# Stage order of the main loop: placement of the first layer's routing stages (top-k gap, weight) relative to the up-projection and expert stages

A Trainium2 kernel in raw Bass, reviewed for correctness before it was run.

## The reference

~~~python
import numpy as np
import jax
import jax.numpy as jnp
def _softmax(x, axis=-1):
    return jax.nn.softmax(x, axis=axis)
def _gelu(x):
    return jax.nn.gelu(x, approximate=True)
def _silu(x):
    return jax.nn.silu(x)
def _sigmoid(x):
    return jax.nn.sigmoid(x)
def _layernorm(x, axis=-1, eps=1e-05):
    m = jnp.mean(x, axis=axis, keepdims=True)
    v = jnp.var(x, axis=axis, keepdims=True)
    return (x - m) / jnp.sqrt(v + eps)
def _scatter_add(tgt, idx, src, axis=0):
    return tgt.at[idx].add(src)
def _segment_sum(src, seg, n):
    return jax.ops.segment_sum(src, seg, n)
kernel_name = 'mk_flamingo_gated_d2_seqx_r4_5016f5'
def setup_inputs(seed: int=0):
    np.random.seed(seed)
    _w = jnp.asarray
    def _rec_inputs():
        import jax
        import jax.numpy as jnp
        _rk = jax.random.key(seed)
        x = 7.22e-05 + 1 * jax.random.normal(jax.random.fold_in(_rk, 1), (8, 256, 512), jnp.float32)
        _lenS = 256 - jax.random.randint(jax.random.fold_in(_rk, 7), (8,), 0, max(1, 256 // 4) + 1, jnp.int32)
        _lenS2 = 256 - jax.random.randint(jax.random.fold_in(_rk, 8), (8,), 0, max(1, 256 // 4) + 1, jnp.int32)
        _ctx_2048P = jax.random.normal(jax.random.fold_in(_rk, 11), (8, 16, 512), jnp.float32)
        _ctx_2048c = jax.random.dirichlet(jax.random.fold_in(_rk, 511), 0.3 * jnp.ones((16,), jnp.float32), (8, 256))
        _ctx_2048t = jnp.einsum('bsk,bkd->bsd', _ctx_2048c, _ctx_2048P)
        _ctx_2048t = _ctx_2048t * jax.lax.rsqrt(jnp.mean(jnp.square(_ctx_2048t)) + 1e-12) * 0.953939
        ctx_2048 = 4.13588e-05 + 0.999923 * (_ctx_2048t + 0.3 * jax.random.normal(jax.random.fold_in(_rk, 611), (8, 256, 512), jnp.float32))
        _g = jax.random.normal(jax.random.fold_in(_rk, 9001), (2, 2), jnp.float32)
        _g = jnp.sign(_g) * jnp.maximum(jnp.abs(_g), 1.0) + (_g == 0) * 1.0
        g_xattn = _g[0]
        g_ffn = _g[1]
        return (x, ctx_2048, g_xattn, g_ffn)
    x, ctx_2048, g_xattn, g_ffn = _rec_inputs()
    def _L0_xattn_setup():
        import jax, jax.numpy as jnp
        import numpy as np
        B, S, DIM, HD = (4, 256, 512, 128)
        H = DIM // HD
        GN_EPS = 0.001
        def _decay_masks(n_heads, seq_len):
            gam = 1.0 - 2.0 ** (-5.0 - jnp.arange(n_heads, dtype=jnp.float32))
            idx = jnp.arange(seq_len, dtype=jnp.float32)
            expo = idx[None, :] - idx[:, None]
            D = jnp.where(expo[None, :, :] <= 0, gam[:, None, None] ** expo[None, :, :], 0.0)
            return D / jnp.sqrt(D.sum(axis=-1))[:, None, :]
        key = jax.random.key(seed)
        ks = jax.random.split(key, 8)
        x = jax.random.normal(ks[0], (B, S, DIM), dtype=jnp.float32)
        k = jax.random.normal(ks[1], (B, S, DIM), dtype=jnp.float32)
        v = jax.random.normal(ks[2], (B, S, DIM), dtype=jnp.float32)
        Wh = jax.random.normal(ks[3], (H, HD, HD), dtype=jnp.float32) / np.sqrt(HD)
        wg_w = jax.random.normal(ks[4], (DIM, DIM), dtype=jnp.float32) / np.sqrt(DIM)
        wo_w = jax.random.normal(ks[5], (DIM, DIM), dtype=jnp.float32) / np.sqrt(DIM)
        gn_gamma = jnp.ones((DIM,), dtype=jnp.float32)
        gn_beta = jnp.zeros((DIM,), dtype=jnp.float32)
        return {'x': x, 'k': k, 'v': v, 'Wh': Wh, 'wg_w': wg_w, 'wo_w': wo_w, 'gn_gamma': gn_gamma, 'gn_beta': gn_beta}
    _L0_xattn_all = _L0_xattn_setup()
    _L0_xattn_in = {k: v for k, v in _L0_xattn_all.items() if k in ('Wh', 'wg_w', 'wo_w', 'gn_gamma', 'gn_beta')}
    del _L0_xattn_all
    def _L0_ffn_setup():
        import jax, jax.numpy as jnp
        import numpy as np
        DIM = 512
        N_EXPERTS = 8
        TOP_K = 2
        key = jax.random.key(seed)
        ks = jax.random.split(key, 5)
        x = jax.random.normal(ks[0], (4, 1024, DIM), dtype=jnp.float32)
        W_up = jax.random.normal(ks[1], (DIM, DIM), dtype=jnp.float32) * (1.0 / np.sqrt(DIM))
        W_down = jax.random.normal(ks[2], (DIM, DIM), dtype=jnp.float32) * (1.0 / np.sqrt(DIM))
        W_gate = jax.random.normal(ks[3], (N_EXPERTS, DIM), dtype=jnp.float32) * (1.0 / np.sqrt(DIM))
        W_expert = jax.random.normal(ks[4], (DIM, DIM), dtype=jnp.float32) * (1.0 / np.sqrt(DIM))
        return {'x': x, 'W_up': W_up, 'W_down': W_down, 'W_gate': W_gate, 'W_expert': W_expert}
    _L0_ffn_all = _L0_ffn_setup()
    _L0_ffn_in = {k: v for k, v in _L0_ffn_all.items() if k in ('W_up', 'W_down', 'W_gate', 'W_expert')}
    del _L0_ffn_all
    def _L1_xattn_setup():
        import jax, jax.numpy as jnp
        import numpy as np
        N_HEAD = 8
        key = jax.random.key(seed)
        k1, k2, k3 = jax.random.split(key, 3)
        b, d, m = (4, 256, 512)
        c, n = (256, 512)
        q = jax.random.normal(k1, (b, d, m), dtype=jnp.float32)
        k = jax.random.normal(k2, (d // d * b, d, n), dtype=jnp.float32).reshape(b, d, n)
        v = jax.random.normal(k3, (b, c, n), dtype=jnp.float32)
        return {'q': q, 'k': k, 'v': v}
    _L1_xattn_all = _L1_xattn_setup()
    _L1_xattn_in = {k: v for k, v in _L1_xattn_all.items() if k in ()}
    del _L1_xattn_all
    def _L1_ffn_setup():
        import jax, jax.numpy as jnp
        import numpy as np
        TOPK = 6
        CAP = 256
        ROUTE_SCALE = 1.0
        key = jax.random.key(seed)
        k = jax.random.split(key, 6)
        B, T, C = (2, 512, 512)
        E, H, HS = (64, 64, 128)
        std = 0.01
        return {'x': jax.random.normal(k[0], (B, T, C), jnp.float32), 'w_gate': jax.random.normal(k[1], (C, E), jnp.float32) * std, 'w_shared_up': jax.random.normal(k[2], (C, 2 * HS), jnp.float32) * std, 'w_shared_down': jax.random.normal(k[3], (HS, C), jnp.float32) * std, 'w_up': jax.random.normal(k[4], (E, C, 2 * H), jnp.float32) * std, 'w_down': jax.random.normal(k[5], (E, H, C), jnp.float32) * std}
    _L1_ffn_all = _L1_ffn_setup()
    _L1_ffn_in = {k: v for k, v in _L1_ffn_all.items() if k in ('w_gate', 'w_shared_up', 'w_shared_down', 'w_up', 'w_down')}
    del _L1_ffn_all
    return {'x': x, 'ctx_2048': ctx_2048, 'g_xattn': g_xattn, 'g_ffn': g_ffn, 'L0_xattn_Wh': _L0_xattn_in['Wh'], 'L0_xattn_wg_w': _L0_xattn_in['wg_w'], 'L0_xattn_wo_w': _L0_xattn_in['wo_w'], 'L0_xattn_gn_gamma': _L0_xattn_in['gn_gamma'], 'L0_xattn_gn_beta': _L0_xattn_in['gn_beta'], 'L0_ffn_W_up': _L0_ffn_in['W_up'], 'L0_ffn_W_down': _L0_ffn_in['W_down'], 'L0_ffn_W_gate': _L0_ffn_in['W_gate'], 'L0_ffn_W_expert': _L0_ffn_in['W_expert'], 'L1_ffn_w_gate': _L1_ffn_in['w_gate'], 'L1_ffn_w_shared_up': _L1_ffn_in['w_shared_up'], 'L1_ffn_w_shared_down': _L1_ffn_in['w_shared_down'], 'L1_ffn_w_up': _L1_ffn_in['w_up'], 'L1_ffn_w_down': _L1_ffn_in['w_down']}
def reference(x, ctx_2048, g_xattn, g_ffn, L0_xattn_Wh, L0_xattn_wg_w, L0_xattn_wo_w, L0_xattn_gn_gamma, L0_xattn_gn_beta, L0_ffn_W_up, L0_ffn_W_down, L0_ffn_W_gate, L0_ffn_W_expert, L1_ffn_w_gate, L1_ffn_w_shared_up, L1_ffn_w_shared_down, L1_ffn_w_up, L1_ffn_w_down):
    import jax
    import jax.numpy as jnp
    def _L0_xattn_ref(x, k, v, Wh, wg_w, wo_w, gn_gamma, gn_beta):
        import jax, jax.numpy as jnp
        import numpy as np
        B, S, DIM, HD = (4, 256, 512, 128)
        H = DIM // HD
        GN_EPS = 0.001
        def _decay_masks(n_heads, seq_len):
            gam = 1.0 - 2.0 ** (-5.0 - jnp.arange(n_heads, dtype=jnp.float32))
            idx = jnp.arange(seq_len, dtype=jnp.float32)
            expo = idx[None, :] - idx[:, None]
            D = jnp.where(expo[None, :, :] <= 0, gam[:, None, None] ** expo[None, :, :], 0.0)
            return D / jnp.sqrt(D.sum(axis=-1))[:, None, :]
        b, s, dim = x.shape
        h, hd, _ = Wh.shape
        xh = x.reshape(b, s, h, hd)
        kh = k.reshape(b, s, h, hd)
        vh = v.reshape(b, s, h, hd)
        Q = jnp.einsum('bshd,hde->bshe', xh, Wh)
        K = jnp.einsum('bshd,hde->bshe', kh, Wh)
        V = jnp.einsum('bshd,hde->bshe', vh, Wh)
        scores = jnp.einsum('bshe,bthe->bhst', Q, K) / jnp.sqrt(jnp.float32(hd))
        Dn = _decay_masks(h, s)
        masked = scores * Dn[None, :, :, :]
        A = jnp.maximum(jnp.abs(masked.sum(axis=0)), 1.0)
        O = jnp.einsum('hst,bthe->bshe', A, V).reshape(b, s, dim)
        mu = O.mean(axis=-1, keepdims=True)
        var = O.var(axis=-1, keepdims=True)
        Y = (O - mu) / jnp.sqrt(var + GN_EPS) * gn_gamma + gn_beta
        W = jax.nn.relu(x @ wg_w)
        return W * Y @ wo_w
    def _L0_ffn_ref(x, W_up, W_down, W_gate, W_expert):
        import jax, jax.numpy as jnp
        import numpy as np
        DIM = 512
        N_EXPERTS = 8
        TOP_K = 2
        logits = jnp.einsum('bsd,ed->bse', x, W_gate)
        routing_weights, selected_experts = jax.lax.top_k(logits, TOP_K)
        shared_out = jnp.einsum('bsd,od->bso', jax.nn.relu(jnp.einsum('bsd,od->bso', x, W_up)), W_down)
        rw = jax.nn.softmax(routing_weights, axis=-1)
        expert_out = jnp.einsum('bsd,do->bso', x, W_expert)
        moe_out = jnp.sum(rw, axis=-1, keepdims=True) * expert_out
        return shared_out + moe_out
    def _L1_xattn_ref(q, k, v):
        import jax, jax.numpy as jnp
        import numpy as np
        N_HEAD = 8
        b, d, m = q.shape
        c = v.shape[1]
        h = N_HEAD
        qh = q.reshape(b * h, d // h, m)
        kh = k.reshape(b * h, d // h, -1)
        vh = v.reshape(b * h, c // h, -1)
        scale = 1.0 / jnp.sqrt(jnp.asarray(d // h, dtype=q.dtype))
        qk = jnp.einsum('bdm,bdn->bmn', qh, kh) * scale
        sm = jax.nn.softmax(qk, axis=-1)
        ret = jnp.einsum('bmn,bcn->bcm', sm, vh)
        return ret.reshape(b, c, m)
    def _L1_ffn_ref(x, w_gate, w_shared_up, w_shared_down, w_up, w_down):
        import jax, jax.numpy as jnp
        import numpy as np
        TOPK = 6
        CAP = 256
        ROUTE_SCALE = 1.0
        B, T, C = x.shape
        E = w_gate.shape[1]
        x_flat = x.reshape(-1, C)
        N = x_flat.shape[0]
        su = x_flat @ w_shared_up
        y_s, g_s = jnp.split(su, 2, axis=-1)
        shared = jax.nn.silu(g_s) * y_s @ w_shared_down
        scores = jax.nn.sigmoid(x_flat @ w_gate)
        _, topk_idx = jax.lax.top_k(scores, TOPK)
        w = jnp.take_along_axis(scores, topk_idx, axis=-1)
        w = w / w.sum(-1, keepdims=True) * ROUTE_SCALE
        flat_e = topk_idx.reshape(-1)
        oh = jax.nn.one_hot(flat_e, E, dtype=jnp.int32)
        pos = jnp.take_along_axis(jnp.cumsum(oh, axis=0), flat_e[:, None], axis=1)[:, 0] - 1
        valid = pos < CAP
        pos_c = jnp.where(valid, pos, CAP - 1)
        token_ids = jnp.repeat(jnp.arange(N), TOPK)
        x_disp = jnp.zeros((E, CAP, C), x.dtype).at[flat_e, pos].set(x_flat[token_ids], mode='drop')
        up = jnp.einsum('ecd,edh->ech', x_disp, w_up)
        g_r, v_r = jnp.split(up, 2, axis=-1)
        h_r = jax.nn.silu(g_r) * v_r
        out_r = jnp.einsum('ech,ehd->ecd', h_r, w_down)
        y_ts = out_r[flat_e, pos_c]
        y_ts = jnp.where(valid[:, None], y_ts, 0.0)
        routed = (y_ts.reshape(N, TOPK, C) * w[:, :, None]).sum(axis=1)
        return (shared + routed).reshape(B, T, C)
    x = x + jnp.tanh(g_xattn[0]) * _L0_xattn_ref(_layernorm(x, axis=-1), ctx_2048, ctx_2048, L0_xattn_Wh, L0_xattn_wg_w, L0_xattn_wo_w, L0_xattn_gn_gamma, L0_xattn_gn_beta)
    x = x + jnp.tanh(g_ffn[0]) * _L0_ffn_ref(_layernorm(x, axis=-1), L0_ffn_W_up, L0_ffn_W_down, L0_ffn_W_gate, L0_ffn_W_expert)
    x = x + jnp.tanh(g_xattn[1]) * _L1_xattn_ref(_layernorm(x, axis=-1), ctx_2048, ctx_2048)
    x = x + jnp.tanh(g_ffn[1]) * _L1_ffn_ref(_layernorm(x, axis=-1), L1_ffn_w_gate, L1_ffn_w_shared_up, L1_ffn_w_shared_down, L1_ffn_w_up, L1_ffn_w_down)
    return x
_drawn_inputs = setup_inputs
def setup_inputs(seed=0):
    import zlib
    import numpy as np
    out = dict(_drawn_inputs(seed))
    spreads = {'g_ffn': (-1.0, 0.6), 'L0_xattn_gn_gamma': (1.0, 0.2), 'L0_xattn_gn_beta': (0.0, 0.1)}
    factors = {'L0_ffn_W_gate': 8.0,
     'L1_ffn_w_gate': 8.0,
     'L1_ffn_w_shared_up': 8.0,
     'L1_ffn_w_shared_down': 8.0,
     'L1_ffn_w_up': 8.0,
     'L1_ffn_w_down': 8.0}
    for name, (base, spread) in spreads.items():
        noise = np.random.default_rng([zlib.crc32(name.encode()), seed]).standard_normal(out[name].shape)
        drawn = base * np.exp(spread * noise) if base else spread * noise
        out[name] = jnp.asarray(drawn.astype(out[name].dtype))
    for name, factor in factors.items():
        out[name] = (out[name] * factor).astype(out[name].dtype)
    return out
~~~

## The kernel before

This version read memory that it had not written, or went out of bounds:

~~~text
RuntimeError: Attempt to read data for sbuf tensor f_rw (id: 74) accessed memory that's uninitialized
~~~

Parts that the change does not touch are left out, as marked.

~~~python
from contextlib import ExitStack
import numpy as np
import concourse.bass as bass
from concourse import mybir
F32 = mybir.dt.float32
BF16 = mybir.dt.bfloat16
U32 = mybir.dt.uint32
ALU = mybir.AluOpType
ACT = mybir.ActivationFunctionType
AX = mybir.AxisListType
P = 128
NB, S, D = 8, 256, 512
T = S // P
NT = NB * T
KC = D // P
H0 = 4
HS = 8
HD = S // HS
G = 4
NG = HS // G
E0 = 8
E1, HE, TOPK, CAP = 64, 64, 6, 256
HT = CAP // P
SH = 128
GN_EPS, LN_EPS = 1e-3, 1e-5
SCALE1 = float(1.0 / np.sqrt(np.float32(HD)))
SKIP = 1.0e6
PAIRS = E1 // 2
# ... lines 29 to 36 left out
def build(nc, io, out):
    dram = lambda name, shape, dt=F32: nc.dram_tensor(name, shape, dt, kind="Internal").ap()
# ... lines 39 to 44 left out
    with ExitStack() as outer:
        def sem(name):
            return outer.enter_context(nc.semaphore(name))
        def sb(name, shape, dt=F32, ctx=outer):
            return ctx.enter_context(nc.sbuf_tensor(name, shape, dt))
# ... lines 50 to 61 left out
        with ExitStack() as mid:
# ... lines 63 to 73 left out
            AT = sb("AT", [P, T, H0, S], ctx=mid)
# ... lines 75 to 88 left out
def setup_and_scores(nc, io, outer, v):
# ... lines 90 to 92 left out
    with ExitStack() as ctx:
        sem = lambda n: outer.enter_context(nc.semaphore(n))
        sb = lambda n, s, d=F32: ctx.enter_context(nc.sbuf_tensor(n, s, d))
        ps = lambda n, s, d=F32: ctx.enter_context(nc.psum_tensor(n, s, d))
# ... lines 97 to 127 left out
        @block.sync
        def _(sp):
            def weights(*names):
                for name in names:
                    t = v[name]
                    ap = t[:, :, :] if len(t.shape) == 3 else t[:, :]
                    sp.dma_start(ap, io[name]).then_inc(weights_in, 16)
            def load_x(b, u):
                sp.dma_start(xin[u][:, :, :], io["x"][bass.ds(b, 1), :, :].rearrange("o (t p) d -> p (o t) d", p=P)).then_inc(x_in[u], 16)
            def load_ctx(b, u):
                sp.dma_start(cT[u][:, :, :], io["ctxT"][bass.ds(b, 1), :, :].rearrange("o p (k s) -> (o p) k s", k=KC)).then_inc(cT_in[u], 16)
            def store(i, b, u):
                sp.wait_ge(v_ok, at(i, u, 2))
                sp.dma_start(v_d[bass.ds(b, 1), :, :].rearrange("o p (t d) -> (o p) t d", t=T), val[u][:, :, :]).then_inc(stored[u], 16)
                sp.wait_ge(xT_ok, at(i, u))
                sp.dma_start(xnT_d[bass.ds(b, 1), :, :].rearrange("o p (k s) -> (o p) k s", k=KC), xnT[u][:, :, :]).then_inc(stored[u], 16)
            sp.dma_start(wh[:, :, :], io["wh"]).then_inc(wh_in, 16)
            sp.dma_start(whT[:, :, :], io["whT"]).then_inc(wh_in, 16)
            for u in range(2):
                load_x(u, u)
                load_ctx(u, u)
            sp.dma_start(gates[:, :], io["gates"]).then_inc(gates_in, 16)
            sp.dma_start(mask[:, :, :, :], io["mask"]).then_inc(mask_in, 16)
            weights("wg", "gamma", "beta", "wo", "wg0", "wupT")
            sp.wait_ge(pool_c, 1)
            sp.dma_start(ids_d.rearrange("(p n) o -> p (n o)", p=P), zids[:, :]).then_inc(ids_zeroed, 16)
            with sp.Fori(0, NB // 2 - 1) as i:
                for u in range(2):
                    sp.wait_ge(x_free, at(i, u))
                    load_x(i * 2 + (2 + u), u)
                    store(i, i * 2 + u, u)
                    sp.wait_ge(cT_free, at(i, u))
                    load_ctx(i * 2 + (2 + u), u)
            weights("wdnT", "wexp", "wg1", "wsu", "wsd")
            last = NB // 2 - 1
            for u in range(2):
                store(last, 2 * last + u, u)
            for u in range(2):
                sp.wait_ge(stored[u], 2 * 16 * (NB // 2))
            sp.wait_ge(weights_in, 16 * 11)
            sp.wait_ge(ids_zeroed, 16)
        @block.gpsimd
        def _(pool):
            g = nc.gpsimd
            g.memset(zids[:, :], 0).then_inc(pool_c, 1)
            g.memset(ident[:, :], 0.0).then_inc(pool_c, 1)
            g.memset(ident16[:, :], 0.0).then_inc(pool_c, 1)
            g.memset(before16[:, :], 1.0).then_inc(pool_c, 1)
            g.memset(ones32[:, :], 1.0)
            g.memset(ones16[:, :], 1.0)
            g.memset(mhalf[:, :], -0.5).then_inc(pool_c, 1)
            g.iota(iota_e[:, :], pattern=[[1, E1]], base=0, channel_multiplier=0, allow_small_or_imprecise_dtypes=True)
            g.iota(tok_f[:, :], pattern=[[0, 1]], base=0, channel_multiplier=1, allow_small_or_imprecise_dtypes=True)
            pool.wait_ge(pool_c, 5)
            for m in (ident, ident16):
                g.affine_select(out=m[:, :], in_=m[:, :], compare_op=ALU.not_equal, fill=1.0, base=0,
                                pattern=[[-1, P]], channel_multiplier=1).then_inc(pool_c, 1)
            g.affine_select(out=before16[:, :], in_=before16[:, :], compare_op=ALU.is_gt, fill=0.0, base=0,
                            pattern=[[1, P]], channel_multiplier=-1).then_inc(pool_c, 1)
            with pool.Fori(0, NB // 2) as i:
                for u in range(2):
                    pool.wait_ge(var_ok, at(i, u))
                    g.tensor_tensor(rstd[:, :], veps[:, :], mhalf[:, :], ALU.pow).then_inc(rstd_ok, 1)
        @block.scalar
        def _(act):
            act.preload_act_table(ACT.Exp)
            act.wait_ge(gates_in, 16)
            nc.scalar.activation(tg_x[:, :], gates[:, 0:2], ACT.Tanh).then_inc(tg_done, 1)
            nc.scalar.activation(tg_f[:, :], gates[:, 2:4], ACT.Tanh).then_inc(tg_done, 1)
            act.wait_ge(gram_mm, 1)
            nc.scalar.activation(gram[:, :, :], pX[:, 0:H0 * P].rearrange("p (h e) -> p h e", h=H0), ACT.Copy).then_inc(gram_ok, 1)
            A = nc.scalar.activation
            def turned(i, u, c):
                if not (isinstance(i, int) and 2 * i + c < 2):
                    act.wait_ge(stored[u], (i + c // 2) * 32)
                act.wait_ge(xT_mm, at(i, c, 3))
                A(xnT[u][:, :, :], pX[:, :].rearrange("p (k s) -> p k s", k=KC), ACT.Copy).then_inc(xT_ok, 1)
            def valued(i, u):
                act.wait_ge(v_mm, at(i, u))
                A(val[u][:, :, :], pY[:, :].rearrange("p (t d) -> p t d", t=T), ACT.Copy).then_inc(v_ok, 1)
            def queried(i, u):
                act.wait_ge(q_mm, at(i, u))
                A(qT[:, :, :], pX[:, :].rearrange("p (k s) -> p k s", k=KC), ACT.Copy).then_inc(q_ok, 1)
            turned(0, 0, 0)
            with act.Fori(0, NB // 2 - 1) as i:
                for u in range(2):
                    queried(i, u)
                    valued(i, u)
                    turned(i, 1 - u, u + 1)
            queried(NB // 2 - 1, 0)
            valued(NB // 2 - 1, 0)
            turned(NB // 2 - 1, 1, 1)
            queried(NB // 2 - 1, 1)
            valued(NB // 2 - 1, 1)
        @block.vector
        def _(dve):
            n = [0]
            def link(ins, sem_, base):
                n[0] += 1
                ins.then_inc(sem_, 1)
                hold(dve, sem_, base + n[0], passed)
            nc.vector.memset(zeros[:, :], 0.0).then_inc(zero_set, 1)
            PER = 3
            with dve.Fori(0, NB // 2) as i:
                for u in range(2):
                    n[0] = u * PER
                    base = i * (2 * PER)
                    dve.wait_ge(x_in[u], i * 16 + 16)
                    for t in range(T):
                        last = nc.vector.bn_stats(st[:, t, :], xin[u][:, t, :])
                    link(last, chain, base)
                    for t in range(T):
                        last = nc.vector.bn_aggr(mv[:, t, :], st[:, t, :])
                    link(last, chain, base)
                    nc.vector.tensor_scalar(veps[:, :], mv[:, :, 1], LN_EPS, None, ALU.add).then_inc(var_ok, 1)
                    dve.wait_ge(xT_mm, at(i, u))
                    dve.wait_ge(rstd_ok, at(i, u))
                    for t in range(T):
                        last = nc.vector.tensor_scalar(xn[u][:, t, :], xin[u][:, t, :], mv[:, t, 0:1], rstd[:, t:t + 1], ALU.subtract, ALU.mult)
                    link(last, chain, base)
                    assert n[0] == (u + 1) * PER
                    dve.sem_inc(xn_ok, 1)
                    dve.sem_inc(x_free, 1)
            nc.vector.memset(AT[:, 1, :, 0:P], 1.0)
            dve.wait_ge(mask_in, 16)
            dve.wait_ge(s_mm, 1)
            for j in range(2):
                nc.vector.tensor_tensor(AT[:, 0, 2 * j:2 * j + 2, :], pS[j][:, :].rearrange("p (h s) -> p h s", h=2),
                                        mask[:, 0, 2 * j:2 * j + 2, :], ALU.mult).then_inc(sc_chain, 1)
            nc.vector.tensor_tensor(AT[:, 1, :, P:S], pS[2][:, :].rearrange("p (h s) -> p h s", h=H0),
                                    mask[:, 1, :, P:S], ALU.mult).then_inc(sc_chain, 1)
            computed = [lambda t: t[:, 0, :, :], lambda t: t[:, 1, :, P:S]]
            for j, part in enumerate(computed):
                dve.wait_ge(sc_chain, 2 + j)
                nc.vector.scalar_tensor_tensor(out=part(mask), in0=part(AT), scalar=-1.0, in1=part(AT), op0=ALU.mult, op1=ALU.max).then_inc(at_done, 1)
            for j, part in enumerate(computed):
                dve.wait_ge(at_done, 1 + j)
                nc.vector.tensor_scalar(part(AT), part(mask), 1.0, None, ALU.max).then_inc(at_done, 1)
            dve.wait_ge(at_done, 4)
        @block.tensor
        def _(pe):
            mm = nc.tensor.matmul
            pe.sem_inc(v_ok, 1)
            pe.sem_inc(xT_mm, 2)
            pe.wait_ge(wh_in, 32)
            for h in range(H0):
                last = mm(pX[:, h * P:(h + 1) * P], whT[:, h, :], whT[:, h, :], start=True, stop=True)
            last.then_inc(gram_mm, 1)
            pe.wait_ge(zero_set, 1)
            for k in range(3):
                mm(pS[k][:, :], zeros[:, 0:P], zeros[:, :], start=True, stop=False, skip_group_check=True)
            pe.wait_ge(pool_c, 8)
            pe.wait_ge(gram_ok, 1)
            def turn(i, u, c):
                pe.wait_ge(xn_ok, at(i, c))
                for t in range(T):
                    for k in range(KC):
                        last = nc.tensor.transpose(pX[:, k * S + t * P:k * S + (t + 1) * P], xn[u][:, t, k * P:(k + 1) * P], ident[:, :])
                last.then_inc(xT_mm, 1)
            def values(i, u):
                pe.wait_ge(cT_in[u], i * 16 + 16)
                pe.wait_ge(v_ok, at(i, u))
                for t in range(T):
                    for h in range(H0):
                        last = mm(pY[:, t * D + h * P:t * D + (h + 1) * P], cT[u][:, h, t * P:(t + 1) * P], wh[:, h, :], start=True, stop=True)
                last.then_inc(v_mm, 1)
            def queries(i, u):
                pe.wait_ge(xT_ok, at(i, u))
                for h in range(H0):
                    last = mm(pX[:, h * S:(h + 1) * S], gram[:, h, :], xnT[u][:, h, :], start=True, stop=True)
                last.then_inc(q_mm, 1)
            def scores(i, u):
                for h in range(H0):
                    mm(pS[h // 2][:, (h % 2) * S:(h % 2 + 1) * S], cT[u][:, h, 0:P], qT[:, h, :], start=False, stop=False, skip_group_check=True)
                    last = mm(pS[2][:, h * P:(h + 1) * P], cT[u][:, h, P:S], qT[:, h, P:S], start=False, stop=False, skip_group_check=True)
                last.then_inc(cT_free, 1)
            turn(0, 0, 0)
            with pe.Fori(0, NB // 2 - 1) as i:
                for u in range(2):
                    queries(i, u)
                    values(i, u)
                    pe.wait_ge(q_ok, at(i, u))
                    turn(i, 1 - u, u + 1)
                    scores(i, u)
            last_pair = NB // 2 - 1
            queries(last_pair, 0)
            values(last_pair, 0)
            pe.wait_ge(q_ok, at(last_pair, 0))
            turn(last_pair, 1, 1)
            scores(last_pair, 0)
            queries(last_pair, 1)
            values(last_pair, 1)
            pe.wait_ge(q_ok, at(last_pair, 1))
            scores(last_pair, 1)
            for k in range(3):
                last = mm(pS[k][:, :], zeros[:, 0:P], zeros[:, :], start=False, stop=True, skip_group_check=True)
            last.then_inc(s_mm, 1)
ORDER = """
F.out0 F.out1 F.keys R.stats F.stats R.norm T.S0 F.norm R.turnA R.turnB T.S1 R.gates F.turnA F.turnB R.up T.S2 R.sigmoid F.gateA
T.S3 R.hot T.P0 F.gateB R.shared T.S4 T.M0 R.pos F.x1a T.Q0 F.x1b F.next F.stats2 T.S5 T.V0 R.down0 R.down1 R.slots T.Q1 F.norm2 F.turn2A
F.turn2B T.V1 T.Q1s R.places T.S6 F.logits F.upA T.Q2 F.upB F.best R.send0 T.V2 T.Q2s T.S7 F.expert0 F.weight T.P1 T.Q3 T.M1 F.expert1
R.send1 T.V3 T.Q4 F.down0 T.Z0 T.A0 T.add0 R.send2 T.Q5 F.down1 T.V4 F.stats3 R.send3 T.Q6 T.V5 T.Q5s F.norm3 T.Q7 T.V6 T.Q6s
T.V7 T.Z1 T.A1 T.add1
""".split()
NW = 3
NP = 4
RELEASES = {
    "F.out0": ("n_ok", 2, 1), "F.out1": ("n_ok", 2, 2), "F.turnA": ("yT_ok", 2, 1), "F.turnB": ("yT_ok", 2, 2),
    "F.gateA": ("zT_ok", 2, 1), "F.gateB": ("zT_ok", 2, 2), "F.x1a": ("x1_ok", 2, 1), "F.x1b": ("x1_ok", 2, 2),
    "F.turn2A": ("x2T_ok", 2, 1), "F.turn2B": ("x2T_ok", 2, 2), "F.logits": ("gap_ok", 1, 1),
    "F.upA": ("uT_ok", 2, 1), "F.upB": ("uT_ok", 2, 2), "F.expert0": ("e_ok", 2, 1), "F.expert1": ("e_ok", 2, 2),
    "F.down0": ("x2_ok", 2, 1), "F.down1": ("x2_ok", 2, 2),
    "T.M0": ("mrow_ok", 2, 1), "T.M1": ("mrow_ok", 2, 2), "T.Z0": ("sums_ok", 2, 1), "T.Z1": ("sums_ok", 2, 2),
    "R.turnA": ("x4T_ok", 2, 1), "R.turnB": ("x4T_ok", 2, 2), "R.gates": ("eg_ok", 1, 1), "R.up": ("shT_ok", 1, 1),
    "R.pos": ("pos_ok", 1, 1), "R.down0": ("acc_ok", 2, 1), "R.down1": ("acc_ok", 2, 2),
}
QUADS = {f"T.S{n}": ("mx_ok", 8, n + 1) for n in range(8)} | {f"T.Q{n}": ("exp_ok", 8, n + 1) for n in range(8)}
def schedule():
    lag = {"F": 0, "T": 1, "R": 2}
    return [(name, s - lag[name[0]]) for s in range(NB + 2) for name in ORDER if 0 <= s - lag[name[0]] < NB]
SCHEDULE = schedule()
def occupants(units, n):
    placed, order = {}, []
    for name, b in SCHEDULE:
        if name in units:
            before = None
            if len(order) >= n:
                old, c = order[-n]
                s, per, k = units[old]
                before = (s, per * c + k)
            placed[name, b] = (len(order) % n, before)
            order.append((name, b))
    return placed
WORK = occupants(RELEASES, NW)
QUAD = occupants(QUADS, 1)
def since(eng, s, n):
    if n > 0:
        eng.wait_ge(s, n)
def steps(stages):
    assert set(stages) <= set(ORDER), set(stages) - set(ORDER)
    for name, b in SCHEDULE:
        if name in stages:
            stages[name](b)
def main_loop(nc, io, outer, v):
    with ExitStack() as ctx:
        sem = lambda n: outer.enter_context(nc.semaphore(n))
        sb = lambda n, s, d=F32: ctx.enter_context(nc.sbuf_tensor(n, s, d))
        ps = lambda n, s, d=F32: ctx.enter_context(nc.psum_tensor(n, s, d))
        ident, ident16, ones32, ones16, before16 = (v[n] for n in "ident ident16 ones32 ones16 before16".split())
        mhalf, iota_e, tok_f, tg_x, tg_f, AT = (v[n] for n in "mhalf iota_e tok_f tg_x tg_f AT".split())
        wg, wo, wupT, wdnT, wexp, wg0, wg1, wsu, wsd = (v[n] for n in "wg wo wupT wdnT wexp wg0 wg1 wsu wsd".split())
        gamma, beta, slots_all, comb_all = (v[n] for n in "gamma beta slots_all comb_all".split())
        xnT_d, v_d, xn4_d, acc_d, ids_d = (v[n] for n in "xnT_d v_d xn4_d acc_d ids_d".split())
        two = lambda name, shape, dt=F32: [sb(f"{name}{u}", shape, dt) for u in range(2)]
        xin = sb("b_x", [P, T, D])
        xnT = sb("b_xnT", [P, KC, S])
        val = sb("b_val", [P, T, D])
        cT = two("b_cT", [P, KC, S])
        key = two("b_key", [P, T, D])
        qry = two("b_qry", [P, T, D])
        norm = sb("f_norm", [P, T, D])
        normT = sb("f_normT", [P, KC, S])
        hT = sb("f_hT", [P, KC, S])
        zT = sb("f_zT", [P, KC, S])
        xs = two("f_xs", [P, T, D])
        stF, mvF, vepsF, rstdF = sb("f_st", [P, T, 6]), sb("f_mv", [P, T, 2]), sb("f_veps", [P, T]), sb("f_rstd", [P, T])
        m8 = sb("f_m8", [P, T, 8])
        gap = sb("f_gap", [P, T, 1])
        egap = sb("f_egap", [P, T, 1])
        rw = sb("f_rw", [P, 3, T])
        probs = [sb(f"t_probs{k}", [P, G, D]) for k in range(NP)]
        psum0 = sb("t_psum", [P, G, D])
        rsum = sb("t_rsum", [P, D])
        rcol = sb("t_rcol", [P, D // HD])
        att = sb("t_att", [P, D])
        nmx = two("t_nmx", [P, KC, G])
        nmr = sb("t_nmr", [P, 2, KC, G])
        nmp = sb("t_nmp", [P, KC, G, HD], BF16)
        mrow = two("t_mrow", [P, D], BF16)
        acc = two("r_acc", [P, T, D])
        normR = sb("r_norm", [P, T, D])
        normRT = sb("r_normT", [P, KC, S])
        stR, mvR, vepsR, rstdR = sb("r_st", [P, T, 6]), sb("r_mv", [P, T, 2]), sb("r_veps", [P, T]), sb("r_rstd", [P, T])
        eg = sb("r_eg", [P, T, E1])
        score = sb("r_score", [P, T, E1])
        top = sb("r_top", [P, T, 8])
        topi = sb("r_topi", [P, T, 8], U32)
        topf = sb("r_topf", [P, T, TOPK])
        onehot = sb("r_onehot", [P, T, TOPK, E1], BF16)
        chosen = sb("r_chosen", [P, T, E1])
        chosen16 = sb("r_chosen16", [P, T, E1], BF16)
        cum = sb("r_cum", [P, E1])
        cum16 = sb("r_cum16", [P, T, E1], BF16)
        post = sb("r_post", [P, T, E1])
        ohp = sb("r_ohp", [P, T, TOPK, E1])
        pos = sb("r_pos", [P, T, TOPK])
        small = sb("r_small", [P, 6, T, TOPK])
        wsum = sb("r_wsum", [P, 2, T])
        addr = sb("r_addr", [P, T, TOPK], U32)
        tok = sb("r_tok", [P, T], U32)
        es = sb("r_es", [P, S])
        shT = sb("r_shT", [P, S])
        quad = ps("quad", [P, G, D])
        work = [ps(f"work{k}", [P, D]) for k in range(NW)]
        pV = ps("t_pV", [P, D])
        def bank(name, b):
            return work[WORK[name, b][0]]
        halves = lambda t: t[:, :].rearrange("p (k s) -> p k s", k=2)
        W = {}
        for name in (
                "o_mm", "nT_mm", "gate_mm", "x1_mm", "x2T_mm", "lg_mm", "up_mm", "ex_mm", "dn_mm",
                "s_mm", "mT_mm", "st_mm", "pv_mm", "z_mm",
                "x4T_mm", "gt_mm", "su_mm", "pos_mm", "sd_mm",
                "f_chain", "t_chain", "r_chain",
                "f_var", "f_rstd_ok", "n_ok", "zT_ok", "x1_ok", "x2n_ok", "gap_ok", "e_ok", "x2_ok", "q_ok",
                "mx_ok", "nmp_ok", "sum_ok", "sums_ok", "att_ok", "x3_ok",
                "r_var", "r_rstd_ok", "x4n_ok", "m_ok", "pos_ok", "route_ok", "shT_ok", "acc_ok",
                "yT_ok", "x2T_ok", "uT_ok", "egap_ok", "mrow_ok", "exp_ok", "kept_ok", "x4T_ok", "eg_ok", "es_ok",
                "zero_ok", "addr_free",
                "x_in", "xnT_in", "val_in", "cT_in0", "cT_in1", "key_in0", "key_in1", "x4st", "accst0", "accst1", "scat"):
            W[name] = sem("b_" + name)
        block = ctx.enter_context(nc.Block())
        @block.sync
        def _(sp):
            def load_front(b):
                sp.dma_start(val[:, :, :], v_d[b, :, :].rearrange("p (t d) -> p t d", t=T)).then_inc(W["val_in"], 16)
                sp.dma_start(xnT[:, :, :], xnT_d[b, :, :].rearrange("p (k s) -> p k s", k=KC)).then_inc(W["xnT_in"], 16)
                sp.dma_start(xin[:, :, :], io["x"][b, :, :].rearrange("(t p) d -> p t d", p=P)).then_inc(W["x_in"], 16)
            def f_keys(b):
                since(sp, W["st_mm"], 8 * (b - 1))
                sp.dma_start(key[b % 2][:, :, :], io["ctx"][b, :, :].rearrange("(t p) d -> p t d", p=P)).then_inc(W[f"key_in{b % 2}"], 16)
                since(sp, W["pv_mm"], 8 * (b - 1))
                sp.dma_start(cT[b % 2][:, :, :], io["ctxT"][b, :, :].rearrange("p (k s) -> p k s", k=KC)).then_inc(W[f"cT_in{b % 2}"], 16)
            def f_next(b):
                if b + 1 < NB:
                    sp.wait_ge(W["x1_ok"], 2 * b + 2)
                    load_front(b + 1)
            def r_rows(b):
                sp.wait_ge(W["x4n_ok"], b + 1)
                sp.dma_start(xn4_d[b * S:(b + 1) * S, :].rearrange("(t p) d -> p t d", p=P), normR[:, :, :]).then_inc(W["x4st"], 16)
            def r_acc(b):
                sp.wait_ge(W["acc_ok"], 2 * b + 2)
                sp.dma_start(acc_d[b * T:(b + 1) * T, :, :].rearrange("t p d -> p t d"), acc[b % 2][:, :, :]).then_inc(W[f"accst{b % 2}"], 16)
            load_front(0)
            steps({"F.keys": f_keys, "F.next": f_next, "R.norm": r_rows, "R.down1": r_acc})
            sp.wait_ge(W["x4st"], 16 * NB)
            for u in range(2):
                sp.wait_ge(W[f"accst{u}"], 16 * (NB // 2))
        @block.gpsimd
        def _(pool):
            g_ = nc.gpsimd
            g_.memset(nmp[:, :, :, :], 0.0).then_inc(W["zero_ok"], 1)
            g_.memset(cum[:, :], 0.0).then_inc(W["zero_ok"], 1)
            def f_rsqrt(k):
                def stage(b):
                    pool.wait_ge(W["f_var"], 3 * b + k)
                    g_.tensor_tensor(rstdF[:, :], vepsF[:, :], mhalf[:, :], ALU.pow).then_inc(W["f_rstd_ok"], 1)
                return stage
            def r_rsqrt(b):
                pool.wait_ge(W["r_var"], b + 1)
                g_.tensor_tensor(rstdR[:, :], vepsR[:, :], mhalf[:, :], ALU.pow).then_inc(W["r_rstd_ok"], 1)
            def sum_up(s):
                g, n = s // KC, s % KC
                def stage(b):
                    pool.wait_ge(W["exp_ok"], 8 * b + s + 1)
                    if n == 1:
                        since(pool, W["z_mm"], 2 * b + g)
                        first = probs[(s - 1) % NP]
                    else:
                        pool.wait_ge(W["sum_ok"], 4 * b + 2 * g + 1)
                        first = psum0
                    g_.tensor_tensor(psum0[:, :, :], first[:, :, :], probs[s % NP][:, :, :], ALU.add).then_inc(W["sum_ok"], 1)
                return stage
            def add(g):
                def stage(b):
                    pool.wait_ge(W["att_ok"], 2 * b + g + 1)
                    since(pool, W[f"accst{b % 2}"], 16 * (b // 2))
                    g_.tensor_tensor(acc[b % 2][:, g, :], xs[b % 2][:, g, :], att[:, :], ALU.add).then_inc(W["x3_ok"], 1)
                return stage
            def send(n):
                def stage(b):
                    if n == 0:
                        pool.wait_ge(W["route_ok"], b + 1)
                    per = T * TOPK // 4
                    for j in range(n * per, (n + 1) * per):
                        t, k = j // TOPK, j % TOPK
                        g_.indirect_dma_start(out=ids_d, out_offset=bass.IndirectOffsetOnAxis(ap=addr[:, t, k:k + 1], axis=0),
                                              in_=tok[:, t:t + 1], in_offset=None, bounds_check=P * P - 1,
                                              oob_is_err=False).then_inc(W["scat"], 16)
                    if n == 3:
                        pool.wait_ge(W["scat"], 16 * T * TOPK * (b + 1))
                        pool.sem_inc(W["addr_free"], 1)
                return stage
            steps({"R.stats": r_rsqrt, "F.stats": f_rsqrt(1), "F.stats2": f_rsqrt(2), "F.stats3": f_rsqrt(3),
                   "T.add0": add(0), "T.add1": add(1), "T.Q1s": sum_up(1), "T.Q2s": sum_up(2), "T.Q5s": sum_up(5), "T.Q6s": sum_up(6),
                   "R.send0": send(0), "R.send1": send(1), "R.send2": send(2), "R.send3": send(3)})
        @block.scalar
        def _(act):
            A = nc.scalar.activation
            act.preload_act_table(ACT.Exp)
            def f_affine(half):
# ... lines 529 to 580 left out
            def r_up(b):
                act.wait_ge(W["su_mm"], b + 1)
                A(es[:, :], bank("R.up", b)[:, S:2 * S], ACT.Exp, scale=-1.0).then_inc(W["es_ok"], 1)
            stages = {"F.turnA": f_affine(0), "F.turnB": f_affine(1), "F.turn2A": f_turn2(0), "F.turn2B": f_turn2(1), "F.best": f_best,
                      "F.upA": f_up(0), "F.upB": f_up(1), "T.M0": rows_of(0), "T.M1": rows_of(1), "T.V3": keep(0), "T.V7": keep(1),
                      "R.turnA": r_turn(0), "R.turnB": r_turn(1), "R.gates": r_gates, "R.up": r_up}
            for s in range(NG * KC):
# ... lines 588 to 590 left out
        def _(dve):
            V = nc.vector
# ... lines 593 to 640 left out
            def f_best(b):
                dve.wait_ge(W["lg_mm"], b + 1)
                p = bank("F.logits", b)
                for t in range(T):
                    ins = V.max(m8[:, t, :], p[:, t * E0:(t + 1) * E0])
# ... lines 646 to 773 left out
            def r_places(b):
# ... lines 775 to 792 left out
                dve.sem_inc(W["route_ok"], 1)
            stages = {"F.stats": f_stats, "F.norm": f_norm, "F.stats2": f_stats2, "F.norm2": f_norm2, "F.best": f_best, "F.weight": f_weight,
                      "F.stats3": f_stats3, "F.norm3": f_norm3, "T.P0": parts(0), "T.P1": parts(1), "T.A0": attended(0), "T.A1": attended(1),
                      "R.stats": r_stats, "R.norm": r_norm, "R.shared": r_shared, "R.sigmoid": r_sigmoid, "R.hot": r_hot,
                      "R.slots": r_slots, "R.places": r_places}
            for t in range(T):
                stages[f"F.gate{'AB'[t]}"] = f_gate(t)
# ... lines 800 to 807 left out
        def _(pe):
# ... lines 809 to 866 left out
            def f_logits(b):
                pe.wait_ge(W["x2T_ok"], 2 * b + 2)
                dst = open_bank("F.logits", b)
                for t in range(T):
                    ins = by_rows(dst[:, t * E0:(t + 1) * E0], normT, wg0, t)
# ... lines 872 to 962 left out
            def r_down(t):
# ... lines 964 to 966 left out
                return stage
            stages = {"F.logits": f_logits, "T.M0": rows_of(0), "T.M1": rows_of(1), "T.Z0": sums(0), "T.Z1": sums(1),
                      "R.gates": r_gates, "R.up": r_up, "R.pos": r_pos}
            for t in range(T):
# ... lines 971 to 986 left out
def experts(nc, io, out, outer, v):
    with ExitStack() as ctx:
        sem = lambda n: outer.enter_context(nc.semaphore(n))
        sb = lambda n, s, d=F32: ctx.enter_context(nc.sbuf_tensor(n, s, d))
        ps = lambda n, s, d=F32: ctx.enter_context(nc.psum_tensor(n, s, d))
        ident, slots_all, comb_all = v["ident"], v["slots_all"], v["comb_all"]
        ids_d, xn4_d, eout_d, acc_d = v["ids_d"], v["xn4_d"], v["eout_d"], v["acc_d"]
        TP = 2 * HT
# ... lines 995 to 1004 left out
        CB = 4
# ... lines 1006 to 1108 left out
        def _(act):
            A = nc.scalar.activation
# ... lines 1111 to 1126 left out
        def _(dve):
            V = nc.vector
# ... lines 1129 to 1193 left out
_SHAPE = (NB, S, D)
# ... lines 1195 to 1197 left out
def kernel(x, ctx_2048, g_xattn, g_ffn, L0_xattn_Wh, L0_xattn_wg_w, L0_xattn_wo_w, L0_xattn_gn_gamma,
# ... lines 1199 to 1205 left out
    arrays = {
# ... lines 1207 to 1209 left out
        "gates": c(np.concatenate([np.tile(a(g_xattn)[None, :], (P, 1)), np.tile(a(g_ffn)[None, :], (P, 1))], axis=1)),
# ... lines 1211 to 1228 left out
    io = {n: nc.dram_tensor("in_" + n, t.shape, F32, kind="ExternalInput").ap() for n, t in arrays.items()}
    out = nc.dram_tensor("out", _SHAPE, F32, kind="ExternalOutput").ap()
# ... lines 1231 to 1234 left out
~~~

## The change

The main loop is unrolled in Python, and every engine walks the one list `ORDER`, running the stages it owns. The change moves `F.best` ahead of `F.upB`, so that ScalarE computes the routing exponential sooner. It also moves `F.weight` ahead of `F.expert0`, so that the routing weight in `f_rw` exists before the expert output is scaled by it. The bank rotation and the stage bodies stay as they are.

~~~diff
--- before.py
+++ after.py
@@ -324,9 +324,9 @@
             last.then_inc(s_mm, 1)
 ORDER = """
 F.out0 F.out1 F.keys R.stats F.stats R.norm T.S0 F.norm R.turnA R.turnB T.S1 R.gates F.turnA F.turnB R.up T.S2 R.sigmoid F.gateA
 T.S3 R.hot T.P0 F.gateB R.shared T.S4 T.M0 R.pos F.x1a T.Q0 F.x1b F.next F.stats2 T.S5 T.V0 R.down0 R.down1 R.slots T.Q1 F.norm2 F.turn2A
-F.turn2B T.V1 T.Q1s R.places T.S6 F.logits F.upA T.Q2 F.upB F.best R.send0 T.V2 T.Q2s T.S7 F.expert0 F.weight T.P1 T.Q3 T.M1 F.expert1
+F.turn2B T.V1 T.Q1s R.places T.S6 F.logits F.upA T.Q2 F.best F.upB R.send0 T.V2 T.Q2s T.S7 F.weight F.expert0 T.P1 T.Q3 T.M1 F.expert1
 R.send1 T.V3 T.Q4 F.down0 T.Z0 T.A0 T.add0 R.send2 T.Q5 F.down1 T.V4 F.stats3 R.send3 T.Q6 T.V5 T.Q5s F.norm3 T.Q7 T.V6 T.Q6s
 T.V7 T.Z1 T.A1 T.add1
 """.split()
 NW = 3
~~~

## The check

The check is the build for the chip, then a run in the instruction-level simulator with its race detector on. The run must end, and the outputs must be finite and agree with the reference within bounds. The ways it can end:

A. it passes
B. a data race: two accesses to the same memory (SBUF, PSUM or DRAM) that nothing orders, a PSUM bank conflict among them
C. a semaphore race: a wait that different increments can meet, or an increment or clear that is not ordered with a wait and can change what the wait sees
D. deadlock or hang: instructions wait on each other for ever, whether the build finds the cycle, the simulator stops, or the run times out
E. NaN or inf turns up in an output or on the way
F. wrong values: finite, but they differ from the reference by more than the check allows
G. a read of memory that was never written or still holds another tile's data, or an access out of bounds
H. the build refuses the kernel: no space, an operand or instruction that the hardware rules do not allow, or a check of the builder such as low-precision accumulation
I. the chip stops the program with an error

## The review, before the run

**The earlier fault.** `rw` (`f_rw`) is written by VectorE's `F.weight`. By the semaphore names and the visible stage tables, the expert results are drained on VectorE under `e_ok`, since ScalarE's table has no `F.expert` entry. The old order ran `F.expert0` before `F.weight` on this in-order queue, so batch 0 read unwritten bytes. With `T.S7 F.weight F.expert0 T.P1 ... F.expert1`, both expert halves follow the write in every batch. This matches the error message.

**Which queues change.** TensorE's visible table has neither `F.best` nor `F.weight`, so its program is unchanged. SyncE and GpSimd own none of the four moved names. ScalarE now runs `F.upA, T.Q2, F.best, F.upB`. VectorE swaps only `F.weight` and `F.expert0`, because `F.upB` is drained on ScalarE (`uT_ok`).

**PSUM banks.** `WORK = occupants(RELEASES, NW)` places only names in `RELEASES`. Neither `F.best` nor `F.weight` is there, and the order of the others is intact. The sequence is still `F.turn2A F.turn2B F.logits F.upA F.upB F.expert0 T.M1 F.expert1`. With three banks:
- `F.expert0` reuses the `F.logits` bank after `gap_ok >= b+1`.
- `T.M1` reuses the `F.upA` bank after `uT_ok >= 2b+1`.
- `F.expert1` reuses the `F.upB` bank after `uT_ok >= 2b+2`.

Each count comes from a stage earlier in `ORDER`. `QUAD` is untouched.

**Deadlock.**
- ScalarE's `F.best` needs the gap from VectorE's `F.best`, which waits `lg_mm >= b+1` from `F.logits`. Nothing before it on VectorE needs `F.upB`.
- TensorE's `F.upB` needs the `F.turn2B` bank (`x2T_ok`), drained earlier on ScalarE.
- `T.S7` needs the quad released by `T.Q2`, which ScalarE still runs before `F.best`.
- VectorE's `F.weight` needs `egap_ok` from ScalarE's `F.best`, now even earlier.
- `F.expert0` then needs TensorE's `F.expert0`, which does not depend on `F.weight`.

No wait points to a later stage.

**Reuse across batches.** `gap`, `egap`, `m8` and `rw` are single buffers. ScalarE overwrites `egap` only after the next batch's gap, which VectorE issues after this batch's `F.weight`. `rw` is rewritten long after `F.expert1`, with the `F.down` and `F.stats3` stages between. The swap shortens neither distance harmfully.

**Stages the old run did not reach (T lag 1, R lag 2).**
- `sum_ok` rises 4 per batch. `sum_up` waits `4b+1` and `4b+3` for its own partial sums.
- `z_mm >= 2b+g` protects `psum0`, and `T.Z0` precedes `T.Q5s`.
- Scatter makes 12 DMAs, 192 counts per batch. The only wait on `scat` is for the full `16 * T * TOPK * (b + 1)`, then `addr_free` rises.
- `acc[b%2]` waits `16*(b//2)` stores. R of batch b-2 runs one step before T of batch b.
- `key` waits `st_mm >= 8(b-1)`, which covers T of batch b-2, its previous reader. `cT` does the same through `pv_mm`.

**Least trusted place.** The VectorE bodies of `F.weight` and `F.expert`, and the `f_chain` bookkeeping, are not shown. If chain thresholds were fixed per stage rather than counted as the Python unrolls, swapping two VectorE stages would shift them. A wait could then pass early or hang. The setup code's `link` increments a Python counter, and an unrolled loop makes a running count natural.

A second open point is whether `F.weight` waits for its last write before `F.expert0` reads it as a per-partition scalar. The two are now adjacent on VectorE. The Trainium skill's "VectorE: DVE Perf Modes" says the pipeline drain does not make such a same-engine read safe without a wait. The `link` convention suggests the wait is there.

**Numerics, shapes and space.** These are unchanged. The pair of softmax weights sums to one.

Chances: A 0.68, B 0.08, C 0.02, D 0.06, E 0.01, F 0.06, G 0.06, H 0.02, I 0.01.

Forecast: A.

## The result

The version deadlocked.

~~~text
DeadlockException: Deadlock detected!
simulate(): machine quiescent with 16 timeline(s) still parked — deadlock:
  core 0 I-1203: parked on SemWait { wait: SyncWait { sync_type: semaphore, id: 143, ant_name: Some("b_st_mm"), wait_mode: sem_ge_imm, wait_value: Some(10), wait_reg: None }, receive_overhead_ns: 8 }
  core 0 I-1205: parked on DeviceAcquire { device: Engine { engine: Activation, component: WAIT_STAGE }, role: OTHER, parts: DeviceParts { mask: 65535, mode: 0 } }
  core 0 I-1207: parked on DeviceAcquire { device: Engine { engine: Activation, component: WAIT_STAGE }, role: OTHER, parts: DeviceParts { mask: 65535, mode: 0 } }
  core 0 I-1209: parked on DeviceAcquire { device: Engine { engine: Activation, component: WAIT_STAGE }, role: OTHER, parts: DeviceParts { mask: 65535, mode: 0 } }
  core 0 I-1212: parked on DeviceAcquire { device: Engine { engine: Activation, component: WAIT_STAGE }, role: OTHER, parts: DeviceParts { mask: 65535, mode: 0 } }
  core 0 I-1958: parked on SemWait { wait: SyncWait { sync_type: semaphore, id: 150, ant_name: Some("b_sd_mm"), wait_mode: sem_ge_imm, wait_value: Some(1), wait_reg: None }, receive_overhead_ns: 7 }
  core 0 I-1960: parked on DeviceAcquire { device: Engine { engine: DVE, component: WAIT_STAGE }, role: OTHER, parts: DeviceParts { mask: 65535, mode: 0 } }
  core 0 I-1962: parked on DeviceAcquire { device: Engine { engine: DVE, component: WAIT_STAGE }, role: OTHER, parts: DeviceParts { mask: 65535, mode: 0 } }
  core 0 I-1964: parked on DeviceAcquire { device: Engine { engine: DVE, component: WAIT_STAGE }, role: OTHER, parts: DeviceParts { mask: 65535, mode: 0 } }
  core 0 I-4021: parked on DeviceAcquire { device: Engine { engine: PE, component: WAIT_STAGE }, role: OTHER, parts: DeviceParts { mask: 65535, mode: 0 } }
  core 0 I-4021: parked on SemWait { wait: SyncWait { sync_type: semaphore, id: 174, ant_name: Some("b_pos_ok"), wait_mode: sem_ge_imm, wait_value: Some(1), wait_reg: None }, receive_overhead_ns: 29 }
  core 0 I-4023: parked on DeviceAcquire { device: Engine { engine: PE, component: WAIT_STAGE }, role: OTHER, parts: DeviceParts { mask: 65535, mode: 0 } }
  core 0 I-525: parked on SemWait { wait: SyncWait { sync_type: semaphore, id: 177, ant_name: Some("b_acc_ok"), wait_mode: sem_ge_imm, wait_value: Some(2), wait_reg: None }, receive_overhead_ns: 0 }
  core 0 I-631: parked on SemWait { wait: SyncWait { sync_type: semaphore, id: 183, ant_name: Some("b_exp_ok"), wait_mode: sem_ge_imm, wait_value: Some(10), wait_reg: None }, receive_overhead_ns: 8 }
  Core 0: PE waits for DVE, DVE waits for PE.
[cut]
~~~

## The repair

A later version passed the same check. Against the failing version:

~~~diff
--- before.py
+++ after.py
@@ -318,19 +318,19 @@
             queries(last_pair, 1)
             values(last_pair, 1)
             pe.wait_ge(q_ok, at(last_pair, 1))
             scores(last_pair, 1)
             for k in range(3):
                 last = mm(pS[k][:, :], zeros[:, 0:P], zeros[:, :], start=False, stop=True, skip_group_check=True)
             last.then_inc(s_mm, 1)
 ORDER = """
 F.out0 F.out1 F.keys R.stats F.stats R.norm T.S0 F.norm R.turnA R.turnB T.S1 R.gates F.turnA F.turnB R.up T.S2 R.sigmoid F.gateA
-T.S3 R.hot T.P0 F.gateB R.shared T.S4 T.M0 R.pos F.x1a T.Q0 F.x1b F.next F.stats2 T.S5 T.V0 R.down0 R.down1 R.slots T.Q1 F.norm2 F.turn2A
+T.S3 R.hot T.P0 F.gateB R.shared T.S4 T.M0 R.pos F.x1a T.Q0 F.x1b F.next F.stats2 T.S5 R.slots T.V0 R.down0 R.down1 T.Q1 F.norm2 F.turn2A
 F.turn2B T.V1 T.Q1s R.places T.S6 F.logits F.upA T.Q2 F.best F.upB R.send0 T.V2 T.Q2s T.S7 F.weight F.expert0 T.P1 T.Q3 T.M1 F.expert1
 R.send1 T.V3 T.Q4 F.down0 T.Z0 T.A0 T.add0 R.send2 T.Q5 F.down1 T.V4 F.stats3 R.send3 T.Q6 T.V5 T.Q5s F.norm3 T.Q7 T.V6 T.Q6s
 T.V7 T.Z1 T.A1 T.add1
 """.split()
 NW = 3
 NP = 4
 RELEASES = {
     "F.out0": ("n_ok", 2, 1), "F.out1": ("n_ok", 2, 2), "F.turnA": ("yT_ok", 2, 1), "F.turnB": ("yT_ok", 2, 2),
     "F.gateA": ("zT_ok", 2, 1), "F.gateB": ("zT_ok", 2, 2), "F.x1a": ("x1_ok", 2, 1), "F.x1b": ("x1_ok", 2, 2),
~~~

## Why

**The bank that closes the loop.** `NW = 3`, and `occupants` gives each unit in `RELEASES` after the first three the release count of the unit three places before it, to be waited for. Around the stop, the units in `ORDER` read `R.pos F.x1a F.x1b R.down0`. So `R.down0` takes the bank that `R.pos` held. `RELEASES` gives `"R.pos": ("pos_ok", 1, 1)`, so for batch 0 the wait is `pos_ok` >= 1*0 + 1 = 1. The tool shows PE parked on `b_pos_ok` at 1.

**Code order.** The failing `ORDER` has `R.pos ... R.down0 R.down1 R.slots`. TensorE reaches `R.down0` after `R.pos`. VectorE reaches `R.down0` before `R.slots`. The VectorE body that raises `pos_ok` is left out. By the visible tables, every R stage listed for VectorE before `R.slots` also stands before `R.pos`, and VectorE had passed all of them with `pos_ok` still below 1, so none of those raised it. The repair moves exactly `R.slots`, so `R.slots` is the holder by inference.

**Who waits for whom.**
- TensorE stands in `R.down0` of batch 0 and waits for `pos_ok`, which VectorE would raise in `R.slots`.
- VectorE stands earlier, in its own `R.down0`, on `b_sd_mm` at 1. By its name, that count comes from TensorE's `R.down0`, whose body is left out.

The tool says the same: `PE waits for DVE, DVE waits for PE.`

**The other waits follow.** R of batch 0 runs at step s = 2, beside T of batch 1.
- ScalarE waits `st_mm` >= 10 = 8*1 + 2. This fits `T.Q1` of batch 1, which stands after `R.down0` in `ORDER`.
- One parked wait is `exp_ok` >= 10. That is `sum_up(1)` on GpSimd in batch 1: 8*1 + 1 + 1.
- The wait `acc_ok` >= 2 is SyncE's `r_acc` for batch 0.

**Not caused by the change.** The part `R.pos ... R.down0 R.down1 R.slots` is the same in both versions. The earlier version stopped on `f_rw`. Its order put `F.expert0` before `F.weight`, so it most likely stopped in batch 0 of F, before any R stage. The change let the run go on to step 2, where the older fault showed.

**The repair.** Its one changed line puts `R.slots` before `T.V0 R.down0 R.down1`. VectorE then drains `R.pos` and raises `pos_ok` before it blocks on `sd_mm`. `R.slots` is not in `RELEASES`, so the bank sequence and TensorE's wait stay the same, and the wait can now be met. It is a cure: the wait that protects the bank remains. The `F.best` and `F.weight` positions stay in the repaired version and have nothing to do with this deadlock.

**Not settled.** The bodies of `R.slots`, VectorE's `R.down0` and `open_bank` are left out. Placing `R.slots` between `T.V0` and `R.down0` should break the cycle too. A fourth work bank is not free: `quad` takes four banks, `work` three and `t_pV` one, which is all eight.

## On a chip

The chip would hang too, because each queue stands at a wait that only a later instruction of the other queue can meet. This rests on the semaphore waits in the tool's message and on the Trainium skill's "Debugging Trainium Hangs", which names unsatisfiable semaphore waits as a cause of hangs; no chip run is shown.

## The review in hindsight

The review put D at 0.06 and forecast A. Its bank check began at `F.turn2A`: it listed `F.turn2A` to `F.expert1` and then said "Each count comes from a stage earlier in `ORDER`." and, in the deadlock part, "No wait points to a later stage." Both hold for the units it walked, but were stated without walking the R units.

It had noted that the old run never reached the R stages, yet under that heading it checked only sums, scatter, stores and loads, not the banks. Four names in the printed `ORDER` show the wait: `R.pos F.x1a F.x1b R.down0` with `NW = 3` makes `R.down0` wait for `pos_ok`.

The raiser of `pos_ok` was left out, so certainty was out of reach. The printed tables still gave the warning. Of the R stages, ScalarE's printed table lists only `R.turnA`, `R.turnB`, `R.gates` and `R.up`. VectorE's listed R stages before `R.slots` all precede `R.pos`, while `R.slots` and `R.places` follow `R.down0`. No listed drain stood between `R.pos` and the reuse of its bank.

The reading of the `f_rw` fault fits the run, which no longer stops there. The doubt about `f_chain` led away from the real place.

## What to carry to other kernels

When a stage list drives several in-order queues and a small pool of banks, walk every unit in the pool: find the stage that releases each bank, and where it stands after the stage that takes the bank over, trace whether anything the releasing engine waits for before it depends on that later stage. Check this above all where the same engine that must release the bank also drains the unit that takes it over. When a change clears an early error, review the whole program beyond it as new code, because later batches and lagging stages may not have run yet.
